# Rescheduling of the last batch, the late token path, the value tiles and two smaller spots across PE, ACT, DVE and Pool

A Trainium2 kernel in raw Bass, reviewed for correctness before it was run.

## The reference

~~~python
import numpy as np
import jax
import jax.numpy as jnp
def _softmax(x, axis=-1):
    return jax.nn.softmax(x, axis=axis)
def _gelu(x):
    return jax.nn.gelu(x, approximate=True)
def _silu(x):
    return jax.nn.silu(x)
def _sigmoid(x):
    return jax.nn.sigmoid(x)
def _layernorm(x, axis=-1, eps=1e-05):
    m = jnp.mean(x, axis=axis, keepdims=True)
    v = jnp.var(x, axis=axis, keepdims=True)
    return (x - m) / jnp.sqrt(v + eps)
def _scatter_add(tgt, idx, src, axis=0):
    return tgt.at[idx].add(src)
def _segment_sum(src, seg, n):
    return jax.ops.segment_sum(src, seg, n)
kernel_name = 'mk_xattn_ffn_d1_seqx_r4_db1f3e'
def setup_inputs(seed: int=0):
    np.random.seed(seed)
    _w = jnp.asarray
    def _rec_inputs():
        import jax
        import jax.numpy as jnp
        _rk = jax.random.key(seed)
        x = -0.000125 + 0.9999 * jax.random.normal(jax.random.fold_in(_rk, 1), (32, 112, 512), jnp.float32)
        _lenS = 112 - jax.random.randint(jax.random.fold_in(_rk, 7), (32,), 0, max(1, 112 // 4) + 1, jnp.int32)
        _lenS2 = 375 - jax.random.randint(jax.random.fold_in(_rk, 8), (32,), 0, max(1, 375 // 4) + 1, jnp.int32)
        _ctx_2048P = jax.random.normal(jax.random.fold_in(_rk, 11), (32, 16, 512), jnp.float32)
        _ctx_2048c = jax.random.dirichlet(jax.random.fold_in(_rk, 511), 0.3 * jnp.ones((16,), jnp.float32), (32, 375))
        _ctx_2048t = jnp.einsum('bsk,bkd->bsd', _ctx_2048c, _ctx_2048P)
        _ctx_2048t = _ctx_2048t * jax.lax.rsqrt(jnp.mean(jnp.square(_ctx_2048t)) + 1e-12) * 0.953939
        ctx_2048 = 1.72703e-05 + 1.00003 * (_ctx_2048t + 0.3 * jax.random.normal(jax.random.fold_in(_rk, 611), (32, 375, 512), jnp.float32))
        return (x, ctx_2048)
    x, ctx_2048 = _rec_inputs()
    def _L0_xattn_setup():
        import jax, jax.numpy as jnp
        import numpy as np
        DIM = 512
        NH = 16
        HD = DIM // NH
        EPS = 1e-06
        IMG_LEN = 257
        def rms_norm(x, w, eps=EPS):
            xf = x.astype(jnp.float32)
            y = xf * jax.lax.rsqrt(jnp.mean(xf * xf, axis=-1, keepdims=True) + eps)
            return y.astype(x.dtype) * w
        def linear(x, w, b):
            return jnp.einsum('blc,oc->blo', x, w) + b
        def attention(q, k, v):
            scale = 1.0 / jnp.sqrt(jnp.asarray(HD, q.dtype))
            scores = jnp.einsum('bqhd,bkhd->bhqk', q, k) * scale
            probs = jax.nn.softmax(scores, axis=-1)
            return jnp.einsum('bhqk,bkhd->bqhd', probs, v)
        key = jax.random.key(seed)
        ks = jax.random.split(key, 12)
        B, L = (2, 2048)
        s = 0.02
        inp = {'x': jax.random.normal(ks[0], (B, L, DIM), jnp.float32), 'context': jax.random.normal(ks[1], (B, 769, DIM), jnp.float32), 'q_w': jax.random.normal(ks[2], (DIM, DIM), jnp.float32) * s, 'q_b': jnp.zeros((DIM,), jnp.float32), 'k_w': jax.random.normal(ks[3], (DIM, DIM), jnp.float32) * s, 'k_b': jnp.zeros((DIM,), jnp.float32), 'v_w': jax.random.normal(ks[4], (DIM, DIM), jnp.float32) * s, 'v_b': jnp.zeros((DIM,), jnp.float32), 'k_img_w': jax.random.normal(ks[5], (DIM, DIM), jnp.float32) * s, 'k_img_b': jnp.zeros((DIM,), jnp.float32), 'v_img_w': jax.random.normal(ks[6], (DIM, DIM), jnp.float32) * s, 'v_img_b': jnp.zeros((DIM,), jnp.float32), 'o_w': jax.random.normal(ks[7], (DIM, DIM), jnp.float32) * s, 'o_b': jnp.zeros((DIM,), jnp.float32), 'norm_q_w': jnp.ones((DIM,), jnp.float32), 'norm_k_w': jnp.ones((DIM,), jnp.float32), 'norm_k_img_w': jnp.ones((DIM,), jnp.float32)}
        return inp
    _L0_xattn_all = _L0_xattn_setup()
    _L0_xattn_in = {k: v for k, v in _L0_xattn_all.items() if k in ('q_w', 'q_b', 'k_w', 'k_b', 'v_w', 'v_b', 'k_img_w', 'k_img_b', 'v_img_w', 'v_img_b', 'o_w', 'o_b', 'norm_q_w', 'norm_k_w', 'norm_k_img_w')}
    del _L0_xattn_all
    def _L0_ffn_setup():
        import jax, jax.numpy as jnp
        import numpy as np
        CAPACITY = 0.125
        HEAD_DIM = 128
        N_HEADS = 16
        N_KV_HEADS = 8
        ROPE_THETA = 10000.0
        EPS = 1e-06
        def _rms_norm(x, w):
            return x * jax.lax.rsqrt(jnp.mean(x * x, axis=-1, keepdims=True) + EPS) * w
        def _rotate_half(t):
            h = t.shape[-1] // 2
            return jnp.concatenate([-t[..., h:], t[..., :h]], axis=-1)
        key = jax.random.key(seed)
        ks = jax.random.split(key, 12)
        B, T, D = (4, 1024, 512)
        I = 2048
        s = 0.02
        return {'hidden_states': jax.random.normal(ks[0], (B, T, D), jnp.float32), 'w_router': jax.random.normal(ks[1], (D,), jnp.float32) * s, 'wq': jax.random.normal(ks[2], (D, N_HEADS * HEAD_DIM), jnp.float32) * s, 'bq': jnp.zeros((N_HEADS * HEAD_DIM,), jnp.float32), 'wk': jax.random.normal(ks[3], (D, N_KV_HEADS * HEAD_DIM), jnp.float32) * s, 'bk': jnp.zeros((N_KV_HEADS * HEAD_DIM,), jnp.float32), 'wv': jax.random.normal(ks[4], (D, N_KV_HEADS * HEAD_DIM), jnp.float32) * s, 'bv': jnp.zeros((N_KV_HEADS * HEAD_DIM,), jnp.float32), 'wo': jax.random.normal(ks[5], (N_HEADS * HEAD_DIM, D), jnp.float32) * s, 'w_gate': jax.random.normal(ks[6], (D, I), jnp.float32) * s, 'w_up': jax.random.normal(ks[7], (D, I), jnp.float32) * s, 'w_down': jax.random.normal(ks[8], (I, D), jnp.float32) * s, 'ln1_w': jnp.ones((D,), jnp.float32), 'ln2_w': jnp.ones((D,), jnp.float32)}
    _L0_ffn_all = _L0_ffn_setup()
    _L0_ffn_in = {k: v for k, v in _L0_ffn_all.items() if k in ('w_router', 'wq', 'bq', 'wk', 'bk', 'wv', 'bv', 'wo', 'w_gate', 'w_up', 'w_down', 'ln1_w', 'ln2_w')}
    del _L0_ffn_all
    return {'x': x, 'ctx_2048': ctx_2048, 'L0_xattn_q_w': _L0_xattn_in['q_w'], 'L0_xattn_q_b': _L0_xattn_in['q_b'], 'L0_xattn_k_w': _L0_xattn_in['k_w'], 'L0_xattn_k_b': _L0_xattn_in['k_b'], 'L0_xattn_v_w': _L0_xattn_in['v_w'], 'L0_xattn_v_b': _L0_xattn_in['v_b'], 'L0_xattn_k_img_w': _L0_xattn_in['k_img_w'], 'L0_xattn_k_img_b': _L0_xattn_in['k_img_b'], 'L0_xattn_v_img_w': _L0_xattn_in['v_img_w'], 'L0_xattn_v_img_b': _L0_xattn_in['v_img_b'], 'L0_xattn_o_w': _L0_xattn_in['o_w'], 'L0_xattn_o_b': _L0_xattn_in['o_b'], 'L0_xattn_norm_q_w': _L0_xattn_in['norm_q_w'], 'L0_xattn_norm_k_w': _L0_xattn_in['norm_k_w'], 'L0_xattn_norm_k_img_w': _L0_xattn_in['norm_k_img_w'], 'L0_ffn_w_router': _L0_ffn_in['w_router'], 'L0_ffn_wq': _L0_ffn_in['wq'], 'L0_ffn_bq': _L0_ffn_in['bq'], 'L0_ffn_wk': _L0_ffn_in['wk'], 'L0_ffn_bk': _L0_ffn_in['bk'], 'L0_ffn_wv': _L0_ffn_in['wv'], 'L0_ffn_bv': _L0_ffn_in['bv'], 'L0_ffn_wo': _L0_ffn_in['wo'], 'L0_ffn_w_gate': _L0_ffn_in['w_gate'], 'L0_ffn_w_up': _L0_ffn_in['w_up'], 'L0_ffn_w_down': _L0_ffn_in['w_down'], 'L0_ffn_ln1_w': _L0_ffn_in['ln1_w'], 'L0_ffn_ln2_w': _L0_ffn_in['ln2_w']}
def reference(x, ctx_2048, L0_xattn_q_w, L0_xattn_q_b, L0_xattn_k_w, L0_xattn_k_b, L0_xattn_v_w, L0_xattn_v_b, L0_xattn_k_img_w, L0_xattn_k_img_b, L0_xattn_v_img_w, L0_xattn_v_img_b, L0_xattn_o_w, L0_xattn_o_b, L0_xattn_norm_q_w, L0_xattn_norm_k_w, L0_xattn_norm_k_img_w, L0_ffn_w_router, L0_ffn_wq, L0_ffn_bq, L0_ffn_wk, L0_ffn_bk, L0_ffn_wv, L0_ffn_bv, L0_ffn_wo, L0_ffn_w_gate, L0_ffn_w_up, L0_ffn_w_down, L0_ffn_ln1_w, L0_ffn_ln2_w):
    import jax
    import jax.numpy as jnp
    def _L0_xattn_ref(x, context, q_w, q_b, k_w, k_b, v_w, v_b, k_img_w, k_img_b, v_img_w, v_img_b, o_w, o_b, norm_q_w, norm_k_w, norm_k_img_w):
        import jax, jax.numpy as jnp
        import numpy as np
        DIM = 512
        NH = 16
        HD = DIM // NH
        EPS = 1e-06
        IMG_LEN = 257
        def rms_norm(x, w, eps=EPS):
            xf = x.astype(jnp.float32)
            y = xf * jax.lax.rsqrt(jnp.mean(xf * xf, axis=-1, keepdims=True) + eps)
            return y.astype(x.dtype) * w
        def linear(x, w, b):
            return jnp.einsum('blc,oc->blo', x, w) + b
        def attention(q, k, v):
            scale = 1.0 / jnp.sqrt(jnp.asarray(HD, q.dtype))
            scores = jnp.einsum('bqhd,bkhd->bhqk', q, k) * scale
            probs = jax.nn.softmax(scores, axis=-1)
            return jnp.einsum('bhqk,bkhd->bqhd', probs, v)
        B, L, _ = x.shape
        ctx_img = context[:, :IMG_LEN]
        ctx_txt = context[:, IMG_LEN:]
        q = rms_norm(linear(x, q_w, q_b), norm_q_w).reshape(B, L, NH, HD)
        k = rms_norm(linear(ctx_txt, k_w, k_b), norm_k_w).reshape(B, -1, NH, HD)
        v = linear(ctx_txt, v_w, v_b).reshape(B, -1, NH, HD)
        k_img = rms_norm(linear(ctx_img, k_img_w, k_img_b), norm_k_img_w).reshape(B, -1, NH, HD)
        v_img = linear(ctx_img, v_img_w, v_img_b).reshape(B, -1, NH, HD)
        img_x = attention(q, k_img, v_img)
        txt_x = attention(q, k, v)
        out = (txt_x + img_x).reshape(B, L, DIM)
        return linear(out, o_w, o_b)
    def _L0_ffn_ref(hidden_states, w_router, wq, bq, wk, bk, wv, bv, wo, w_gate, w_up, w_down, ln1_w, ln2_w):
        import jax, jax.numpy as jnp
        import numpy as np
        CAPACITY = 0.125
        HEAD_DIM = 128
        N_HEADS = 16
        N_KV_HEADS = 8
        ROPE_THETA = 10000.0
        EPS = 1e-06
        def _rms_norm(x, w):
            return x * jax.lax.rsqrt(jnp.mean(x * x, axis=-1, keepdims=True) + EPS) * w
        def _rotate_half(t):
            h = t.shape[-1] // 2
            return jnp.concatenate([-t[..., h:], t[..., :h]], axis=-1)
        B, T, D = hidden_states.shape
        k = max(1, int(T * CAPACITY))
        scores = jnp.einsum('btd,d->bt', hidden_states, w_router)
        _, idx = jax.lax.top_k(scores, k)
        idx = jnp.sort(idx, axis=-1)
        b = jnp.arange(B)[:, None]
        sel = hidden_states[b, idx]
        sel_scores = scores[b, idx]
        S = B * k
        x = sel.reshape(S, D)
        pos = idx.reshape(S)
        inv_freq = 1.0 / ROPE_THETA ** (jnp.arange(0, HEAD_DIM, 2, dtype=jnp.float32) / HEAD_DIM)
        ang = pos.astype(jnp.float32)[:, None] * inv_freq
        cos = jnp.concatenate([jnp.cos(ang), jnp.cos(ang)], axis=-1)[:, None, :]
        sin = jnp.concatenate([jnp.sin(ang), jnp.sin(ang)], axis=-1)[:, None, :]
        h = _rms_norm(x, ln1_w)
        q = (h @ wq + bq).reshape(S, N_HEADS, HEAD_DIM)
        kk = (h @ wk + bk).reshape(S, N_KV_HEADS, HEAD_DIM)
        v = (h @ wv + bv).reshape(S, N_KV_HEADS, HEAD_DIM)
        q = q * cos + _rotate_half(q) * sin
        kk = kk * cos + _rotate_half(kk) * sin
        rep = N_HEADS // N_KV_HEADS
        kk = jnp.repeat(kk, rep, axis=1)
        v = jnp.repeat(v, rep, axis=1)
        att = jnp.einsum('shd,thd->hst', q, kk) / np.sqrt(HEAD_DIM)
        causal = jnp.tril(jnp.ones((S, S), bool))
        att = jnp.where(causal[None], att, jnp.finfo(att.dtype).min)
        att = jax.nn.softmax(att, axis=-1)
        attn_out = jnp.einsum('hst,thd->shd', att, v).reshape(S, N_HEADS * HEAD_DIM) @ wo
        x1 = x + attn_out
        h2 = _rms_norm(x1, ln2_w)
        mlp = jax.nn.silu(h2 @ w_gate) * (h2 @ w_up) @ w_down
        processed = x1 + mlp
        gate = jax.nn.sigmoid(sel_scores).reshape(S, 1)
        gated = gate * processed + (1.0 - gate) * x
        output = hidden_states.at[b, idx].set(gated.reshape(B, k, D))
        return output
    x = x + _L0_xattn_ref(_layernorm(x, axis=-1), ctx_2048, L0_xattn_q_w, L0_xattn_q_b, L0_xattn_k_w, L0_xattn_k_b, L0_xattn_v_w, L0_xattn_v_b, L0_xattn_k_img_w, L0_xattn_k_img_b, L0_xattn_v_img_w, L0_xattn_v_img_b, L0_xattn_o_w, L0_xattn_o_b, L0_xattn_norm_q_w, L0_xattn_norm_k_w, L0_xattn_norm_k_img_w)
    x = x + _L0_ffn_ref(_layernorm(x, axis=-1), L0_ffn_w_router, L0_ffn_wq, L0_ffn_bq, L0_ffn_wk, L0_ffn_bk, L0_ffn_wv, L0_ffn_bv, L0_ffn_wo, L0_ffn_w_gate, L0_ffn_w_up, L0_ffn_w_down, L0_ffn_ln1_w, L0_ffn_ln2_w)
    return x
_drawn_inputs = setup_inputs
def setup_inputs(seed=0):
    import zlib
    import numpy as np
    out = dict(_drawn_inputs(seed))
    spreads = {'L0_xattn_q_b': (0.0, 0.617),
     'L0_xattn_k_b': (0.0, 0.8),
     'L0_xattn_v_b': (0.0, 0.1),
     'L0_xattn_k_img_b': (0.0, 0.8),
     'L0_xattn_v_img_b': (0.0, 0.1),
     'L0_xattn_o_b': (0.0, 0.1),
     'L0_xattn_norm_q_w': (1.0, 0.6),
     'L0_xattn_norm_k_w': (1.0, 0.6),
     'L0_xattn_norm_k_img_w': (1.0, 0.6),
     'L0_ffn_bq': (0.0, 0.8),
     'L0_ffn_bk': (0.0, 0.8),
     'L0_ffn_bv': (0.0, 0.675),
     'L0_ffn_ln1_w': (1.0, 0.6),
     'L0_ffn_ln2_w': (1.0, 0.6)}
    factors = {'L0_ffn_w_router': 2.905,
     'L0_ffn_wq': 8.0,
     'L0_ffn_wk': 8.0,
     'L0_ffn_wv': 4.977,
     'L0_ffn_wo': 3.75,
     'L0_ffn_w_gate': 4.47,
     'L0_ffn_w_up': 4.384,
     'L0_ffn_w_down': 4.396}
    for name, (base, spread) in spreads.items():
        noise = np.random.default_rng([zlib.crc32(name.encode()), seed]).standard_normal(out[name].shape)
        drawn = base * np.exp(spread * noise) if base else spread * noise
        out[name] = jnp.asarray(drawn.astype(out[name].dtype))
    for name, factor in factors.items():
        out[name] = (out[name] * factor).astype(out[name].dtype)
    return out
~~~

## The kernel before

This version passed the check below.

Parts that the change does not touch are left out, as marked.

~~~python
from contextlib import ExitStack
import concourse.bass as bass
from concourse import mybir
ACT = mybir.ActivationFunctionType
ALU = mybir.AluOpType
AX = mybir.AxisListType
F32 = mybir.dt.float32
F32R = mybir.dt.float32r
BF16 = mybir.dt.bfloat16
B, L, D = 32, 112, 512
IMG, CTX = 257, 375
TXT = CTX - IMG
NH, HD = 16, 32
P = 128
KC = D // P
GH = P // HD
NG = NH // GH
IMG_MAIN = IMG - 1
TAIL = TXT
NKEY = CTX + 1
CHUNK_C = TXT + 1
CTXC = TXT + IMG_MAIN
TOK_ROWS = (L, TXT, P, P)
KEY_AT = (None, 0, TAIL + 1, TAIL + 1 + P)
LN_EPS, RMS_EPS = 1e-5, 1e-6
SCALE = HD ** -0.5
NT = B * L // P
CTX_PARTS = (slice(0, TXT), slice(TXT, CTXC))
CHUNKS = [(0, CHUNK_C), (CHUNK_C, P), (CHUNK_C + P, P)]
TOPK = max(1, int(L * 0.125))
S = B * TOPK
NC = S // L
BPC = B // NC
FH, FKV, FD = 16, 8, 128
FF = 2048
FC = FF // P
FSCALE = FD ** -0.5
HALF = FD // 2
LAG = 3
WARM = 16
MASKED = -1e30
FAR = 1000.0
EARLY = NC - 1
EARLY_B = EARLY * BPC
RANK_BANK = (None, 6, 0)
HEADS = [*range(FH, FH + FKV), *range(FH)]
NHEAD = FH + FKV
AMONG = LAG + 1
VALUE_TILES = [(half, c) for half in range(2) for c in range(EARLY)] + [(half, EARLY) for half in range(2)]
def build(nc, t, out):
    with ExitStack() as ctx:
        def sb(name, shape, dt=F32):
            return ctx.enter_context(nc.sbuf_tensor(name, shape, dt))
        def sem(name):
            return ctx.enter_context(nc.semaphore(name))
        ps = ctx.enter_context(nc.psum_tensor("ps", [P, 8, 512], F32))
        bank0, bank1 = ps[:, 0, :], ps[:, 1, :]
        vtail_dram = nc.dram_tensor("vtail_dram", (B, D), F32, kind="Internal").ap()
        q_dram = nc.dram_tensor("q_dram", (P, KC, B * L), F32, kind="Internal").ap()
        xh_dram = nc.dram_tensor("xh_dram", (B * L, 2 * D), F32, kind="Internal").ap()
# ... lines 61 to 80 left out
        def p1(name, shape, dt=F32):
            return phase1.enter_context(nc.sbuf_tensor(name, shape, dt))
        W = ["q", "k", "k_img", "v_img", "v", "o"]
# ... lines 84 to 102 left out
        cos_tab, sin_tab = (under_qT.enter_context(nc.sbuf_tensor(n, [L, P], F32)) for n in ("cos_tab", "sin_tab"))
        normed_last = under_qT.enter_context(nc.sbuf_tensor("normed_last", [L, D], F32))
# ... lines 105 to 112 left out
        def qp(name, shape, dt=F32):
            return q_phase.enter_context(nc.sbuf_tensor(name, shape, dt))
# ... lines 115 to 165 left out
        ring = [raw_weights.enter_context(nc.sbuf_tensor(f"ring{j}", [P, 4 * FF], F32)) for j in range(3)]
        raw_weights.close()
        over_v_img = ExitStack()
        over_v_img.enter_context(nc.sbuf_tensor("ring_front", [P, 6 * FF], F32))
        x_last = over_v_img.enter_context(nc.sbuf_tensor("x_last", [L, D], F32))
# ... lines 171 to 183 left out
        wo_hi = over_bv.enter_context(nc.sbuf_tensor("wo_hi", [P, 2, D], F32R))
# ... lines 185 to 189 left out
        over_hT = under_hT.enter_context(nc.sbuf_tensor("over_hT", [P, KC, S], F32))
# ... lines 191 to 193 left out
        hT_lo = over_normed.enter_context(nc.sbuf_tensor("hT_lo", [P, KC, S], F32R))
# ... lines 195 to 197 left out
        gate_junk = under_cos.enter_context(nc.sbuf_tensor("gate_junk", [L, D], F32))
# ... lines 199 to 202 left out
        qT = qk.enter_context(nc.sbuf_tensor("qT", [P, FH, S], F32))
        kT = qk.enter_context(nc.sbuf_tensor("kT", [P, FKV, S], F32))
        qk.close()
        over_q = ExitStack()
        attn_hi = over_q.enter_context(nc.sbuf_tensor("attn_hi", [P, FH, S], F32R))
        over_q.close()
        mlp = ExitStack()
        m_prod = mlp.enter_context(nc.sbuf_tensor("m_prod", [P, 2, S], F32))
        m_hi = mlp.enter_context(nc.sbuf_tensor("m_hi", [P, 3, S], F32R))
        m_lo = mlp.enter_context(nc.sbuf_tensor("m_lo", [P, 3, S], F32R))
        down_hi = mlp.enter_context(nc.sbuf_tensor("down_hi", [P, 4, D], F32R))
        rstd_row = mlp.enter_context(nc.sbuf_tensor("rstd_row", [P, S], F32))
        root_row = mlp.enter_context(nc.sbuf_tensor("root_row", [P, S], F32))
        mlp.enter_context(nc.sbuf_tensor("mlp_gap", [P, FH * S - 10 * S - 4 * D], F32))
        gate_up_hi = mlp.enter_context(nc.sbuf_tensor("gate_up_hi", [P, 3, 2, KC, P], F32R))
# ... lines 218 to 220 left out
        mid_raw = over_vals.enter_context(nc.sbuf_tensor("mid_raw", [P, KC, S], F32))
        mid_sq = over_vals.enter_context(nc.sbuf_tensor("mid_sq", [P, KC, S], F32))
# ... lines 223 to 233 left out
        attn_lo = over_cos_k.enter_context(nc.sbuf_tensor("attn_lo", [P, 2, S], F32R))
        over_cos_k.close()
        rotated = over_cos_k.enter_context(nc.sbuf_tensor("rotated", [P, 2, S], F32))
# ... lines 237 to 255 left out
        q_bias_loaded, q_loaded = sem("q_bias_loaded"), sem("q_loaded")
        b0_full, b0_done, b1_full, b1_done = sem("b0_full"), sem("b0_done"), sem("b1_full"), sem("b1_done")
        mean_full, xT_lo_done = sem("mean_full"), sem("xT_lo_done")
        sq_done, rms_inv = sem("sq_done"), sem("rms_inv")
# ... lines 260 to 276 left out
        ring_loaded = [sem(f"ring_loaded{j}") for j in range(3)]
        rank_step, rank_done, chosen_ready, before_full, hot_ready = sem("rank_step"), sem("rank_done"), sem("chosen_ready"), sem("before_full"), sem("hot_ready")
        tok_full, tok_ready, rope_full, rope_ready = sem("tok_full"), sem("tok_ready"), sem("rope_full"), sem("rope_ready")
        gathered = [sem(f"gathered{c}") for c in range(NC)]
        sums_ready, root_ready, rstd_ready, normed_ready = sem("sums_ready"), sem("root_ready"), sem("rstd_ready"), sem("normed_ready")
        hT_full, hT_ready = sem("hT_full"), sem("hT_ready")
        head_full, head_read, head_ready = sem("head_full"), sem("head_read"), sem("head_ready")
        val_full, val_ready = sem("val_full"), sem("val_ready")
# ... lines 285 to 300 left out
        def key_slot(n, k):
            if k == 2:
                return b1_full, b1_done, bank1, 3 * n - 1 if not isinstance(n, int) or n else 0
            return b0_full, b0_done, bank0, 4 * n + k // 2
        def value_slot(n, k):
            if k == 1:
                return b1_full, b1_done, bank1, 3 * n if not isinstance(n, int) or n else 1
            return b0_full, b0_done, bank0, 4 * n + 2 + k // 2
        def o_slot(i):
            return 3 * i + 4 if not isinstance(i, int) or i < B - 1 else 3 * B - 1
# ... lines 311 to 318 left out
        PIECES = 2 * len(W)
        PIECE_AT = {5 * j // 2: j + 2 for j in range(PIECES - 2)}
# ... lines 321 to 327 left out
        def _(sp):
# ... lines 329 to 354 left out
            def pre():
# ... lines 356 to 370 left out
                for k in range(NT + 2):
                    if k + 4 < NT:
                        sp.wait_ge(xT_lo_done, k + 1)
                        sp.wait_ge(ln1_step, 2 * k + 1)
                        load_x(k + 4)
                    if k in PIECE_AT:
                        sp.wait_ge(piece_hi, 2 * PIECE_AT[k] - 2)
                        sp.wait_ge(piece_lo, PIECE_AT[k] - 1)
                        load_piece(PIECE_AT[k])
                    if k == 9:
                        load_rows(((nq_row, "norm_q_w"), (w_txt[:], "norm_k_w"), (w_img[:], "norm_k_img_w")), norms_loaded)
# ... lines 382 to 454 left out
        def _(pool):
# ... lines 456 to 493 left out
            def pre():
                nc.gpsimd.memset(ident[:], 0.0)
                nc.gpsimd.memset(later[:], 1.0).then_inc(consts_zeroed, 1)
                pool.wait_ge(consts_zeroed, 1)
                nc.gpsimd.affine_select(out=ident[:], in_=ident[:], compare_op=ALU.not_equal, fill=1.0, base=0,
                                        pattern=[[-1, P]], channel_multiplier=1)
                nc.gpsimd.affine_select(out=later[:], in_=later[:], compare_op=ALU.is_ge, fill=0.0, base=-1,
                                        pattern=[[1, L]], channel_multiplier=-1)
                nc.gpsimd.memset(top[0][:], 0.0)
# ... lines 503 to 515 left out
                for k in range(NT + 1):
# ... lines 517 to 527 left out
                    if k == 25:
# ... lines 529 to 531 left out
                        pool.wait_ge(consts2, 1)
                        nc.gpsimd.affine_select(out=causal[:], in_=causal[:], compare_op=ALU.is_ge, fill=MASKED, base=0,
                                                pattern=[[-1, L]], channel_multiplier=1)
                        nc.gpsimd.affine_select(out=ident_bf[:], in_=ident_bf[:], compare_op=ALU.not_equal, fill=1.0, base=0,
                                                pattern=[[-1, L]], channel_multiplier=1).then_inc(consts2, 1)
                for k in range(1, 4):
# ... lines 538 to 604 left out
            pool.wait_ge(tok_ready, 2)
            pool.wait_ge(xh_stored, 16 * B)
            gather(EARLY)
            weights_lo(1)
            token_roots(slice(EARLY, NC), 2)
            pool.wait_ge(normed_ready, NC)
            weights_lo(2)
            weights_lo(3)
            def rotate(t_):
                pool.wait_ge(head_read, t_ + 1)
                h = HEADS[t_]
                dst = qT[:, h, :] if h < FH else kT[:, h - FH, :]
                nc.gpsimd.tensor_tensor(dst, dst, rotated_half(t_), ALU.add).then_inc(head_ready, 1)
            for t_ in range(NHEAD):
                if t_ + 4 < NHEAD:
                    weights_lo(t_ + 4)
                rotate(t_)
            for h in range(FH):
                pool.wait_ge(w_hi_done, FH + FKV + 2 + h + 1)
                nc.gpsimd.tensor_tensor(wo_lo[:, h, :], wo[:, h, :], wo_hi[:, h % 2].bitcast(F32), ALU.subtract).then_inc(w_lo_done, 1)
            def half_rest(j, e):
                pool.wait_ge(gate_up_hi_done, 2 * j + e + 1)
                w, lo = ((w_gate, w_gate_lo), (w_up, w_up_lo))[e]
                cols = slice(j * P, (j + 1) * P)
                nc.gpsimd.tensor_tensor(lo[:, :, cols], w[:, :, cols], gate_up_hi[:, j % 3, e].bitcast(F32), ALU.subtract).then_inc(gate_up_lo_done, 1)
            def gate_up_rest(j):
                half_rest(j, 0)
                half_rest(j, 1)
            gate_up_rest(0)
            gate_up_rest(1)
            half_rest(2, 0)
            pool.wait_ge(sums_ready, NC + 1)
            nc.gpsimd.tensor_tensor(rstd[:], sums[:], neg_half[0:L].to_broadcast([L, NC]), ALU.pow).then_inc(rstd_ready, 1)
            pool.wait_ge(rstd_ready, 3)
            nc.gpsimd.tensor_tensor(sums[:], sums[:], pos_half[0:L].to_broadcast([L, NC]), ALU.pow).then_inc(root_ready, 1)
            half_rest(2, 1)
            pool.wait_ge(silu_step, 1)
            for j in range(FC):
                if 0 < j < FC - 2:
                    gate_up_rest(j + 2)
                pool.wait_ge(down_hi_done, j + 1)
                nc.gpsimd.tensor_tensor(w_down_lo[:, j, :], w_down[:, j, :], down_hi[:, j % 4].bitcast(F32), ALU.subtract).then_inc(down_lo_done, 1)
                if 3 <= j < 3 + KC:
                    pool.wait_ge(row_ready, 2)
                    pool.wait_ge(mid_squared, KC)
                    nc.gpsimd.tensor_tensor(mid_raw[:, j - 3, :], mid_raw[:, j - 3, :], root_row[:], ALU.mult).then_inc(mid_scaled, 1)
            for c in range(NC):
                pool.wait_ge(final_ready, c + 1)
                nc.gpsimd.indirect_dma_start(out.rearrange("b l d -> (b l) d"), bass.IndirectOffsetOnAxis(ap=tok[:, c:c + 1], axis=0),
                                             keep[:, c], None).then_inc(scattered, 16)
            pool.wait_ge(scattered, 16 * NC)
        @block.scalar
        def _(act):
            def split_ctx(n, part):
                cols = CTX_PARTS[part]
                if part == 0:
                    act.wait_ge(ctx_loaded, 16 * n + 16)
                nc.scalar.activation(ctx_hi[:, :, cols], ctx_raw[:, :, cols], ACT.Copy).then_inc(ctx_hi_done, 1)
            def x_hi(t_):
                act.wait_ge(x_loaded[t_ % 4], 32 * (t_ // 4) + 32 if t_ else 16)
                if t_ >= 2:
                    act.wait_ge(qp_full, t_ - 1)
                nc.scalar.activation(xT_hi[t_ % 2][:], xc[t_ % 4], ACT.Copy).then_inc(xT_hi_done, 1)
            def q_squares(t_):
                act.wait_ge(qp_done, t_ + 1)
                if t_:
# ... lines 671 to 715 left out
                act.wait_ge(full, slot + 1)
                if not isinstance(n, int) or n:
                    act.wait_ge(pv_full, 4 * n)
                nc.scalar.activation(dst[:], bank, ACT.Copy).then_inc(done, 1)
            def value_text(i):
                act.wait_ge(b0_full, 4 * i + 4)
                nc.scalar.activation(v_txt[0:TXT], bank0[0:TXT], ACT.Copy).then_inc(b0_done, 1)
            def o_hi(i):
                act.wait_ge(pv_done, 4 * i + 4)
                nc.scalar.activation(oT_hi[:], oT, ACT.Copy).then_inc(oT_hi_done, 1)
            def pre():
                def query_piece(c):
                    act.wait_ge(centred, c + 1)
                    nc.scalar.activation(w_hi["q"][:, c, :], stage[:, c // 2, D * (c % 2):D * (c % 2) + D], ACT.Copy).then_inc(piece_hi, 1)
                def piece(j):
                    act.wait_ge(piece_loaded[j % 2], 16 * (j // 2) + 16)
                    nc.scalar.activation(w_hi[W[j // 2]][:, 2 * (j % 2):2 * (j % 2) + 2, :],
                                         stage[:, j % 2, :].rearrange("p (c o) -> p c o", c=2), ACT.Copy).then_inc(piece_hi, 2)
                by_segment = pick_rows[:].rearrange("p (g s) -> p g s", s=2)
                x_hi(0)
                for c in range(KC):
                    query_piece(c)
                act.wait_ge(consts_ready, 1)
                for k in range(NT + 1):
                    if k + 1 < NT:
                        x_hi(k + 1)
                    if k:
                        q_squares(k - 1)
                    if k >= 2:
                        q_copy(k - 2)
                    if k:
                        q_scale(k - 1)
                    if k - 3 in PIECE_AT:
                        piece(PIECE_AT[k - 3])
                    if k == 12:
                        act.wait_ge(pick_loaded, 16)
                        nc.scalar.activation(pick_c[:, :, 0:TXT], by_segment[:, :, 0:1].to_broadcast([P, NG, TXT]), ACT.Copy)
                        nc.scalar.activation(pick_c[:, :, TXT:CHUNK_C], by_segment[:, :, 1:2], ACT.Copy)
                    if k == 14:
                        nc.scalar.activation(pick_img[:], by_segment[:, :, 1:2].to_broadcast([P, NG, P]), ACT.Copy).then_inc(pick_ready, 1)
                    if k == 18:
                        act.wait_ge(tails_loaded, 16)
                        nc.scalar.activation(k_tail_hi[:], ctx_tail, ACT.Copy).then_inc(tail_split, 1)
                    if k in (22, 24):
                        split_ctx(0, k // 2 - 11)
                squares(0, 1)
                q_copy(NT - 1)
                squares(0, 2)
                squares(0, 3)
                act.wait_ge(pro_done, 1)
                act.wait_ge(sq_done, 3)
                nc.scalar.activation(sq_junk[0:B, 0:D], tail_proj, ACT.Square, scale=D ** -0.5, accum_out=sq_sum[0:B, 4:5]).then_inc(tail_step, 1)
                act.wait_ge(consts_ready, 3)
                split_kq(0)
                value_image(0, 0)
            def body(i, n, m, p):
                value_image(i, 1)
                if p is not None:
                    o_hi(p)
                else:
                    act.wait_ge(consts_ready, 3)
                value_text(i)
                split_ctx(n, 0)
                split_ctx(n, 1)
# ... lines 780 to 789 left out
                value_image(n, 0)
            def o_hi_part(i, g):
                act.wait_ge(pv_done, 4 * i + g + 1)
                nc.scalar.activation(oT_hi[:, g], oT[:, g], ACT.Copy).then_inc(oT_hi_done, 1)
# ... lines 794 to 800 left out
                    act.wait_ge(sums_ready, c)
                nc.scalar.activation(tok_junk[:], xh_sel[:, c, 1], ACT.Square, accum_out=sums[:, c:c + 1]).then_inc(sums_ready, 1)
            def token_normed(c):
                nc.scalar.activation(normed[:, c], xh_sel[:, c, 1], ACT.Copy, scale=rstd[:, c:c + 1]).then_inc(normed_ready, 1)
            def hT_early(kc):
                act.wait_ge(hT_full, kc + 1)
                at = FH + FKV + kc
                nc.scalar.activation(hT_hi[:, kc, 0:EARLY * L], ps[:, 2 + kc, 0:EARLY * L], ACT.Copy, scale=fvec[:, at:at + 1]).then_inc(hT_hi_done, 1)
            def last(i, p):
                value_image(i, 1)
                o_hi(p)
                value_weights_hi(0)
                value_weights_hi(1)
                token_squares(0)
                turn_top(i, 0)
                turn_top(i, 1)
                token_squares(1)
                exps(i, 0)
                value_text(i)
                token_squares(2)
                exps(i, 1)
                exps(i, 2)
                o_hi_part(i, 0)
                act.wait_ge(rstd_ready, 1)
                token_normed(0)
                exps(i, 3)
                o_hi_part(i, 1)
                token_normed(1)
                token_normed(2)
                act.wait_ge(fvec_loaded, 16)
                hT_early(0)
                o_hi_part(i, 2)
                for kc in range(1, KC):
                    hT_early(kc)
                o_hi_part(i, 3)
            over_batches(act, pre, body, last)
            def weights_hi(t_):
                act.wait_ge(*((ring_loaded[1], 16) if t_ < FKV else (ring_loaded[0], 32)))
                if t_ == 0:
                    act.wait_ge(b1_full, o_slot(B - 1) + 1)
                if t_ >= 4:
                    act.wait_ge(head_full, t_ - 3)
                w, _, hi = head_weights(t_)
                nc.scalar.activation(hi, w, ACT.Copy).then_inc(w_hi_done, 1)
            for h in range(4):
                weights_hi(h)
            act.wait_ge(rope_full, 2)
            for k, table in enumerate((cos, sin)):
                nc.scalar.activation(table[:], ps[:, 6 + k, 0:S], ACT.Copy).then_inc(rope_ready, 1)
            for k, table in enumerate((cos_k, sin_k)):
                nc.scalar.activation(table[:], ps[:, 6 + k, 0:S], ACT.Copy, scale=FSCALE).then_inc(rope_ready, 1)
            for kc in range(KC):
                at = FH + FKV + kc
                act.wait_ge(hT_full, KC + 2 * (kc // 2) + 2)
                nc.scalar.activation(hT_hi[:, kc, EARLY * L:S], ps[:, kc // 2, L * (kc % 2):L * (kc % 2 + 1)], ACT.Copy,
                                     scale=fvec[:, at:at + 1]).then_inc(hT_hi_done, 1)
            for h in range(4, FH + FKV):
                weights_hi(h)
            act.wait_ge(val_ready, 2 * NC)
            act.wait_ge(ring_loaded[2], 16)
            def turn_evac(k):
                c = k % NC
                act.wait_ge(pT_full, k + 1)
                h = k // NC
                if c == 0 and h >= 2:
# ... lines 866 to 941 left out
        def _(dve):
# ... lines 943 to 979 left out
            def add_tail(i, g):
                dve.wait_ge(img_summed, 4 * i + g + 1)
                last_rows = slice(P - HD, CHUNK_C)
                nc.vector.scalar_tensor_tensor(prob_img[last_rows, g % 2], prob[last_rows, g % 2, 0, :], ones_last[last_rows, 0:1],
                                               prob_img[last_rows, g % 2], ALU.mult, ALU.add).then_inc(tail_added, 1)
            def normalise(i, g):
                dve.wait_ge(pv_full, 4 * i + g + 1)
                bank = ps[:, 6 + g % 2, 0:4 * L].rearrange("p (k q) -> p k q", k=4)
# ... lines 988 to 1001 left out
            def ln2(p):
# ... lines 1003 to 1006 left out
                nc.vector.bn_aggr(ln2_mv[:], ln2_stats[:]).then_inc(ln2_step, 1)
            def ranks(q):
                dve.wait_ge(score_turned, q + 1)
                score_row = ps[0:L, 7, 2 * L:3 * L]
                nc.vector.scalar_tensor_tensor(equal, score_row, score_now[:], later[:], ALU.is_equal, ALU.mult).then_inc(rank_step, 1)
                dve.wait_ge(rank_step, q + 1)
                nc.vector.scalar_tensor_tensor(equal, score_row, score_now[:], equal, ALU.is_ge, ALU.subtract,
                                               accum_out=rank[:, bass.ds(q, 1)]).then_inc(rank_done, 1)
            def score(p):
                dve.wait_ge(h_ready, p + 1)
# ... lines 1017 to 1019 left out
            def pre():
                def piece(j):
                    dve.wait_ge(piece_hi, 2 * j + 2)
                    c2 = slice(2 * (j % 2), 2 * (j % 2) + 2)
# ... lines 1024 to 1030 left out
                for c in range(KC):
                    centre(c)
                piece(0)
                piece(1)
                x_rest(1)
                ln1(0)
# ... lines 1037 to 1041 left out
                for k in range(1, NT):
                    if 1 < k < NT - 1:
                        x_rest(k + 1)
                    if k + 2 < NT:
                        ln1(k + 2)
                    if k - 4 in PIECE_AT:
                        piece(PIECE_AT[k - 4])
                    if k == 14:
                        dve.wait_ge(norms_loaded, 16 * 3)
# ... lines 1051 to 1083 left out
            def choose(rows, turn):
                dve.wait_ge(rank_done, rows.stop)
                nc.vector.tensor_scalar(chosen[:, rows], rank[:, rows], TOPK + 0.5, None, ALU.is_lt).then_inc(chosen_ready, 1)
            def place(rows, turn):
# ... lines 1088 to 1097 left out
            def body(i, n, m, p):
# ... lines 1099 to 1126 left out
                if p is not None:
                    ranks(p)
                normalise(i, 0)
                add_tail(i, 1)
                scale_k(n, 3)
                normalise(i, 1)
                add_tail(i, 2)
                add_tail(i, 3)
                normalise(i, 2)
                tail_keys(n)
                normalise(i, 3)
            def o_rest_part(i, g):
                dve.wait_ge(oT_hi_done, i + g + 1)
                nc.vector.tensor_tensor(oT_lo[:, g], oT[:, g], oT_hi[:, g].bitcast(F32), ALU.subtract).then_inc(oT_lo_done, 1)
            def hT_rest(kc):
                at = FH + FKV + kc
                dve.wait_ge(hT_hi_done, kc + 1)
                nc.vector.scalar_tensor_tensor(hT_lo[:, kc, 0:EARLY * L], ps[:, 2 + kc, 0:EARLY * L], fvec[:, at:at + 1],
                                               hT_hi[:, kc, 0:EARLY * L].bitcast(F32), ALU.mult, ALU.subtract).then_inc(hT_ready, 1)
            def last(i, p):
                group_max(i, 0)
                o_rest(p)
                group_max(i, 1)
                group_max(i, 2)
                add_residual(p)
                group_max(i, 3)
                ln2(p)
                score(p)
                normalise(i, 0)
                normalise(i, 1)
                o_rest_part(i, 0)
                o_rest_part(i, 1)
                normalise(i, 2)
                o_rest_part(i, 2)
                normalise(i, 3)
                o_rest_part(i, 3)
                ranks(p)
                dve.wait_ge(fvec_loaded, 16)
                hT_rest(0)
                hT_rest(1)
            over_batches(dve, pre, body, last)
            dve.wait_ge(b1_full, o_slot(B - 1) + 1)
            dve.wait_ge(xres_ready, B)
            dve.wait_ge(xh_stored, 16 * (B - 1))
            dve.wait_ge(out_ready, B - 1)
            nc.vector.tensor_tensor(xh[:, 0], bank1[0:L], x_last[:], ALU.add).then_inc(b1_done, 1)
            ln2(B - 1)
            hT_rest(2)
            hT_rest(3)
            def add_value_bias(m):
                half, c = VALUE_TILES[m]
                cols = slice(512 * half, 512 * half + 512)
                dve.wait_ge(val_full, m + 1)
                nc.vector.tensor_tensor(vals[:, c, cols], ps[0:L, 2 + m % 4, :], bv_row[:, cols], ALU.add).then_inc(val_ready, 1)
            dve.wait_ge(fvec_loaded, 32)
            score(B - 1)
            add_value_bias(0)
            ranks(B - 1)
            choose(slice(EARLY_B, B), 2)
            place(slice(EARLY_B, B), 2)
            tokens(slice(EARLY, NC), 2)
            add_value_bias(1)
            add_value_bias(2)
            dve.wait_ge(gathered[EARLY], 16)
            nc.vector.scalar_tensor_tensor(normed_last[:], xh_sel[:, EARLY, 1], 1.0, xh_sel[:, EARLY, 1], ALU.mult, ALU.mult,
                                           accum_out=sums[:, EARLY:NC]).then_inc(sums_ready, 1)
            add_value_bias(3)
            dve.wait_ge(rstd_ready, 2)
            nc.vector.tensor_scalar(normed_last[:], xh_sel[:, EARLY, 1], rstd[:, EARLY:NC], None, ALU.mult).then_inc(normed_ready, 1)
            add_value_bias(4)
            for kc in range(KC):
                at = FH + FKV + kc
                dve.wait_ge(hT_hi_done, KC + 2 * (kc // 2) + 2)
                nc.vector.scalar_tensor_tensor(hT_lo[:, kc, EARLY * L:S], ps[:, kc // 2, L * (kc % 2):L * (kc % 2 + 1)], fvec[:, at:at + 1],
                                               hT_hi[:, kc, EARLY * L:S].bitcast(F32), ALU.mult, ALU.subtract).then_inc(hT_ready, 1)
            for m in range(5, 2 * NC):
                add_value_bias(m)
            dve.wait_ge(rope_ready, 4)
            dve.wait_ge(out_stored, 16 * B + 16)
            def rope(t_, parts=range(3)):
                if 0 in parts:
                    dve.wait_ge(head_full, t_ + 1)
                    if t_ >= 4:
                        dve.wait_ge(head_ready, t_ - 3 if t_ < NHEAD - AMONG else t_ - 1)
                h = HEADS[t_]
                head, bias = ps[:, t_ % 2, 0:S], fvec[:, h:h + 1]
                dst = qT[:, h, :] if h < FH else kT[:, h - FH, :]
                c_, s_ = (cos, sin) if h < FH else (cos_k, sin_k)
                r = rotated_half(t_)
                if 0 in parts:
                    nc.vector.scalar_tensor_tensor(r[0:HALF], head[HALF:P], bias[HALF:P], s_[HALF:P], ALU.add, ALU.mult)
                if 1 in parts:
                    nc.vector.scalar_tensor_tensor(r[HALF:P], head[0:HALF], bias[0:HALF], s_[0:HALF], ALU.add, ALU.mult)
                if 2 in parts:
                    nc.vector.scalar_tensor_tensor(dst, head, bias, c_[:], ALU.add, ALU.mult).then_inc(head_read, 1)
            for t_ in range(NHEAD - AMONG):
                rope(t_)
            def scale_probs(k):
                c = k % NC
                dve.wait_ge(prob_ready, k + 1)
# ... lines 1227 to 1320 left out
        def _(pe):
# ... lines 1322 to 1432 left out
            def weighted_values(i, g, n):
                pe.wait_ge(exp_done, 8 * i + 2 * g + 2)
                if g == 0:
                    pe.wait_ge(vtail_loaded, 16 * i + 16)
                    pe.wait_ge(b0_done, 4 * i + 4)
                    pe.wait_ge(b1_done, value_slot(i, 1)[3] + 1)
                if g >= 2:
# ... lines 1440 to 1496 left out
            def body(i, n, m, p):
# ... lines 1498 to 1527 left out
                if p is not None:
                    pe.wait_ge(rank_done, i)
                weighted_values(i, 1, n)
                scores_T(i, 3)
# ... lines 1532 to 1537 left out
            def output_part(i, g):
# ... lines 1539 to 1542 left out
                if g == KC - 1:
                    made.then_inc(b1_full, 1)
            def fill(bank, turns):
                for _ in range(turns):
                    nc.tensor.transpose(ps[:, bank, 0:P], ident[:], ident[:])
            def last(i, p):
                scores(i, 0)
                values(i, 2, range(0, 2))
                scores(i, 1)
                output(p, range(0, 2))
                scores(i, 2)
                pe.wait_ge(pv_done, 4 * i)
                turn_top(i, 0)
                output(p, range(2, 4))
                scores(i, 3)
                values(i, 2, range(2, 4))
                turn_top(i, 1)
                scores_T(i, 0)
                pe.wait_ge(b1_done, o_slot(p) + 1)
                fill(1, 10)
                scores_T(i, 1)
                weighted_values(i, 0, None)
                scores_T(i, 2)
                weighted_values(i, 1, None)
                scores_T(i, 3)
                weighted_values(i, 2, None)
                weighted_values(i, 3, None)
                output_part(i, 0)
                output_part(i, 1)
                pe.wait_ge(normed_ready, EARLY)
                for kc in range(KC):
                    for c in range(EARLY):
                        made = nc.tensor.transpose(ps[:, 2 + kc, c * L:(c + 1) * L], normed[:, c, kc * P:(kc + 1) * P], ident[0:L, 0:L])
                    made.then_inc(hT_full, 1)
                output_part(i, 2)
                pe.wait_ge(b0_done, 4 * i + 4)
                fill(0, 6)
                pe.wait_ge(pv_done, 4 * i + 4)
                turn_score(p)
                output_part(i, 3)
            over_batches(pe, pre, body, last)
            def value_tile(m, chunks=range(KC)):
                half, c = VALUE_TILES[m]
                if 0 in chunks:
                    pe.wait_ge(w_lo_done, half + 1)
                    if m >= 4:
                        pe.wait_ge(val_ready, m - 3)
                cols, w_cols = slice(c * L, (c + 1) * L), slice(512 * half, 512 * half + 512)
                for kc in chunks:
                    if m in (0, 2 * EARLY):
                        pe.wait_ge(hT_ready, KC * (m > 0) + kc + 1)
                    made = mm3(ps[0:L, 2 + m % 4, :], hT_hi[:, kc, cols], hT_lo[:, kc, cols], wv_hi[:, kc, w_cols], wv_lo[:, kc, w_cols],
                               kc == 0, kc == KC - 1)
                if KC - 1 in chunks:
                    made.then_inc(val_full, 1)
            first, second = range(0, 2), range(2, 4)
            value_tile(0)
            value_tile(1, first)
            turn_score(B - 1)
            value_tile(1, second)
            count_before(slice(EARLY_B, B), 2)
            value_tile(2, range(0, 1))
            find_tokens(range(EARLY, NC), 2)
            value_tile(2, range(1, KC))
            pe.wait_ge(rope_loaded, 32)
            pe.wait_ge(rank_done, B)
            for k, table in enumerate((cos_tab, sin_tab)):
                nc.tensor.matmul(ps[:, 6 + k, 0:S], table[:], hot, start=True, stop=True).then_inc(rope_full, 1)
            value_tile(3)
            value_tile(4, first)
            pe.wait_ge(normed_ready, NC)
            for kc in range(KC):
                made = nc.tensor.transpose(ps[:, kc // 2, L * (kc % 2):L * (kc % 2 + 1)], normed_last[:, kc * P:(kc + 1) * P], ident[0:L, 0:L])
                if kc % 2:
                    made.then_inc(hT_full, 2)
            value_tile(4, second)
            value_tile(5, first)
            value_tile(5, second)
            value_tile(6)
            value_tile(7)
            def project_head(t_):
                pe.wait_ge(w_lo_done, t_ + 3)
                if t_ >= 2:
                    pe.wait_ge(head_read, t_ - 1)
                _, lo, hi = head_weights(t_)
                for kc in range(KC):
                    made = mm3(ps[:, t_ % 2, 0:S], hi[:, kc, :], lo[:, kc, :], hT_hi[:, kc, :], hT_lo[:, kc, :], kc == 0, kc == KC - 1)
                made.then_inc(head_full, 1)
            for t_ in range(NHEAD - AMONG):
                project_head(t_)
            pe.wait_ge(val_ready, 2 * NC)
            def att(k):
                h, c = k // NC, k % NC
                if c == 0:
                    pe.wait_ge(head_ready, FKV + h + 1)
                if k >= 2:
                    pe.wait_ge(prob_ready, k - 1)
                o_ = ps[0:L, 4 + k % 2, 0:(c + 1) * L]
                nc.tensor.matmul(o_, qT[:, h, c * L:(c + 1) * L], kT[:, h // 2, 0:(c + 1) * L], start=True, stop=False)
                nc.tensor.matmul(o_[:, c * L:(c + 1) * L], ident_bf[:], causal[:], start=False, stop=True).then_inc(att_full, 1)
            def turn_probs(k):
                c = k % NC
                pe.wait_ge(prob_scaled, k + 1)
                if k:
                    pe.wait_ge(pT_ready, k)
                for b in range(c + 1):
                    last = nc.tensor.transpose(ps[0:L, 6, b * L:(b + 1) * L], prob2[:, k % (LAG + 1), b * L:(b + 1) * L], ident[0:L, 0:L])
# ... lines 1650 to 1675 left out
            for k in range(FH * NC):
# ... lines 1677 to 1685 left out
                elif k == FH * NC - 2:
                    output_T(FH - 3, first)
            weigh(FH - 2)
            turn_probs(FH * NC - 3)
# ... lines 1690 to 1692 left out
            turn_probs(FH * NC - 1)
            output_T(FH - 2, first)
            weigh(FH - 1)
            output_T(FH - 2, second)
            output_T(FH - 1)
            def down(j):
# ... lines 1699 to 1753 left out
def kernel(**inputs):
# ... lines 1755 to 1793 left out
    for k, v in arrays.items():
        feeds[f"in_{k}_dram"] = v
        t[k] = nc.dram_tensor(f"in_{k}_dram", v.shape, mybir.dt.from_np(v.dtype), kind="ExternalInput").ap()
    out = nc.dram_tensor("out_dram", (B, L, D), F32, kind="ExternalOutput").ap()
# ... lines 1798 to 1801 left out
~~~

## The change

The change reorders work around the hand-over from cross-attention to the FFN so that engines wait less on each other. DVE defers the ranking of batch B-2 until the transposed activations are split, ACT evacuates the last attention groups earlier among the scalings of the transposes, and PE drops a filler burst and interleaves later value tiles with the token search. Explicit waits on `hT_full` and `rank_done` replace orderings that the old position of the ranking supplied. Weight splitting in the prologue and ahead of the MLP is also moved by a step.

~~~diff
--- before.py
+++ after.py
@@ -631,14 +631,13 @@
                 half_rest(j, 0)
                 half_rest(j, 1)
             gate_up_rest(0)
             gate_up_rest(1)
-            half_rest(2, 0)
             pool.wait_ge(sums_ready, NC + 1)
             nc.gpsimd.tensor_tensor(rstd[:], sums[:], neg_half[0:L].to_broadcast([L, NC]), ALU.pow).then_inc(rstd_ready, 1)
             pool.wait_ge(rstd_ready, 3)
             nc.gpsimd.tensor_tensor(sums[:], sums[:], pos_half[0:L].to_broadcast([L, NC]), ALU.pow).then_inc(root_ready, 1)
-            half_rest(2, 1)
+            gate_up_rest(2)
             pool.wait_ge(silu_step, 1)
             for j in range(FC):
                 if 0 < j < FC - 2:
                     gate_up_rest(j + 2)
@@ -742,12 +741,12 @@
                     if k:
                         q_squares(k - 1)
                     if k >= 2:
                         q_copy(k - 2)
+                    if k - 3 in PIECE_AT:
+                        piece(PIECE_AT[k - 3])
                     if k:
                         q_scale(k - 1)
-                    if k - 3 in PIECE_AT:
-                        piece(PIECE_AT[k - 3])
                     if k == 12:
                         act.wait_ge(pick_loaded, 16)
                         nc.scalar.activation(pick_c[:, :, 0:TXT], by_segment[:, :, 0:1].to_broadcast([P, NG, TXT]), ACT.Copy)
                         nc.scalar.activation(pick_c[:, :, TXT:CHUNK_C], by_segment[:, :, 1:2], ACT.Copy)
@@ -827,13 +826,13 @@
                 o_hi_part(i, 1)
                 token_normed(1)
                 token_normed(2)
                 act.wait_ge(fvec_loaded, 16)
+                o_hi_part(i, 2)
                 hT_early(0)
-                o_hi_part(i, 2)
+                o_hi_part(i, 3)
                 for kc in range(1, KC):
                     hT_early(kc)
-                o_hi_part(i, 3)
             over_batches(act, pre, body, last)
             def weights_hi(t_):
                 act.wait_ge(*((ring_loaded[1], 16) if t_ < FKV else (ring_loaded[0], 32)))
                 if t_ == 0:
@@ -1156,13 +1155,13 @@
                 normalise(i, 1)
                 o_rest_part(i, 0)
                 o_rest_part(i, 1)
                 normalise(i, 2)
+                normalise(i, 3)
                 o_rest_part(i, 2)
-                normalise(i, 3)
                 o_rest_part(i, 3)
-                ranks(p)
                 dve.wait_ge(fvec_loaded, 16)
+                dve.wait_ge(hT_full, KC)
                 hT_rest(0)
                 hT_rest(1)
             over_batches(dve, pre, body, last)
             dve.wait_ge(b1_full, o_slot(B - 1) + 1)
@@ -1172,14 +1171,16 @@
             nc.vector.tensor_tensor(xh[:, 0], bank1[0:L], x_last[:], ALU.add).then_inc(b1_done, 1)
             ln2(B - 1)
             hT_rest(2)
             hT_rest(3)
+            ranks(B - 2)
             def add_value_bias(m):
                 half, c = VALUE_TILES[m]
                 cols = slice(512 * half, 512 * half + 512)
                 dve.wait_ge(val_full, m + 1)
                 nc.vector.tensor_tensor(vals[:, c, cols], ps[0:L, 2 + m % 4, :], bv_row[:, cols], ALU.add).then_inc(val_ready, 1)
             dve.wait_ge(fvec_loaded, 32)
+            dve.wait_ge(rank_done, B - 1)
             score(B - 1)
             add_value_bias(0)
             ranks(B - 1)
             choose(slice(EARLY_B, B), 2)
@@ -1189,11 +1190,11 @@
             add_value_bias(2)
             dve.wait_ge(gathered[EARLY], 16)
             nc.vector.scalar_tensor_tensor(normed_last[:], xh_sel[:, EARLY, 1], 1.0, xh_sel[:, EARLY, 1], ALU.mult, ALU.mult,
                                            accum_out=sums[:, EARLY:NC]).then_inc(sums_ready, 1)
-            add_value_bias(3)
             dve.wait_ge(rstd_ready, 2)
             nc.vector.tensor_scalar(normed_last[:], xh_sel[:, EARLY, 1], rstd[:, EARLY:NC], None, ALU.mult).then_inc(normed_ready, 1)
+            add_value_bias(3)
             add_value_bias(4)
             for kc in range(KC):
                 at = FH + FKV + kc
                 dve.wait_ge(hT_hi_done, KC + 2 * (kc // 2) + 2)
@@ -1574,10 +1575,8 @@
                     for c in range(EARLY):
                         made = nc.tensor.transpose(ps[:, 2 + kc, c * L:(c + 1) * L], normed[:, c, kc * P:(kc + 1) * P], ident[0:L, 0:L])
                     made.then_inc(hT_full, 1)
                 output_part(i, 2)
-                pe.wait_ge(b0_done, 4 * i + 4)
-                fill(0, 6)
                 pe.wait_ge(pv_done, 4 * i + 4)
                 turn_score(p)
                 output_part(i, 3)
             over_batches(pe, pre, body, last)
@@ -1596,28 +1595,28 @@
                 if KC - 1 in chunks:
                     made.then_inc(val_full, 1)
             first, second = range(0, 2), range(2, 4)
             value_tile(0)
-            value_tile(1, first)
+            value_tile(1)
+            value_tile(2, range(0, 1))
             turn_score(B - 1)
-            value_tile(1, second)
+            value_tile(2, range(1, 3))
             count_before(slice(EARLY_B, B), 2)
-            value_tile(2, range(0, 1))
+            value_tile(2, range(3, KC))
+            value_tile(3, range(0, 1))
             find_tokens(range(EARLY, NC), 2)
-            value_tile(2, range(1, KC))
+            value_tile(3, range(1, KC))
             pe.wait_ge(rope_loaded, 32)
             pe.wait_ge(rank_done, B)
             for k, table in enumerate((cos_tab, sin_tab)):
                 nc.tensor.matmul(ps[:, 6 + k, 0:S], table[:], hot, start=True, stop=True).then_inc(rope_full, 1)
-            value_tile(3)
-            value_tile(4, first)
+            value_tile(4)
+            value_tile(5, first)
             pe.wait_ge(normed_ready, NC)
             for kc in range(KC):
                 made = nc.tensor.transpose(ps[:, kc // 2, L * (kc % 2):L * (kc % 2 + 1)], normed_last[:, kc * P:(kc + 1) * P], ident[0:L, 0:L])
                 if kc % 2:
                     made.then_inc(hT_full, 2)
-            value_tile(4, second)
-            value_tile(5, first)
             value_tile(5, second)
             value_tile(6)
             value_tile(7)
             def project_head(t_):
~~~

## The check

The check is the build for the chip, then a run in the instruction-level simulator with its race detector on. The run must end, and the outputs must be finite and agree with the reference within bounds. The ways it can end:

A. it passes
B. a data race: two accesses to the same memory (SBUF, PSUM or DRAM) that nothing orders, a PSUM bank conflict among them
C. a semaphore race: a wait that different increments can meet, or an increment or clear that is not ordered with a wait and can change what the wait sees
D. deadlock or hang: instructions wait on each other for ever, whether the build finds the cycle, the simulator stops, or the run times out
E. NaN or inf turns up in an output or on the way
F. wrong values: finite, but they differ from the reference by more than the check allows
G. a read of memory that was never written or still holds another tile's data, or an access out of bounds
H. the build refuses the kernel: no space, an operand or instruction that the hardware rules do not allow, or a check of the builder such as low-precision accumulation
I. the chip stops the program with an error

## The review, before the run

**Ranking of batch 30, moved past `hT_rest(3)`.** This deserves the least trust, because the old `ranks(p)` waited on `score_turned` 31 and so carried ordering for what followed it.
- `hT_lo` is allocated through `over_normed`, so `hT_rest(0)` presumably overwrites `normed`, which PE is still transposing. Previously `score_turned` covered this, since `turn_score(p)` follows all the transposes. Now `dve.wait_ge(hT_full, KC)` covers it. PE increments once per `kc` on the last of three transposes, so 4 means every read of `normed` has ended.
- `score(B - 1)` overwrites `score_now`, which `ranks(30)` reads. `dve.wait_ge(rank_done, B - 1)` asks for 31, and `ranks(0..30)` give exactly 31.
- Bank 7: `turn_score(31)` rewrites the score row. It needs the score of batch 31, which DVE issues only after that wait, so the read by `ranks(30)` is finished. The rope matmuls into banks 6 and 7 still wait for `rank_done` B.
- `equal` and `rank` are used again by `ranks(31)`, so they are still live at the new place.
- No cycle is visible. Before `ranks(30)`, DVE needs `b1_full` 96, and PE reaches it through `turn_score(30)`, whose score DVE issued long before.

**Attention tail.** DVE runs `normalise(3)` before `o_rest_part(2)`. It needs `pv_full` 128, and PE issues `weighted_values(i, 3)` before any `output_part`. Adjacent normalises of opposite parity already occur for groups 0 and 1. `o_rest_part(31, 2)` waits for `oT_hi_done` 34: 31 whole batches plus the third part. ACT `o_hi_part(2)` and `(3)` need only `pv_done`. `hT_early(0)` needs PE past `output_part(1)`, whose operands are already produced.

**Removed fill.** `weighted_values(i, 0)` already waits for `b0_done` at `4 * i + 4`, so bank 0 was free before. No later code reads what the fill wrote.

**Value tiles.** Tiles 0 to 3 use banks 2 to 5. Tile 0 waits for `hT_ready` 1 to 4, so all four banks are drained before tile 1. Split chunks cover 0, 1–2, 3 and 0, 1–3, so each tile gets one start, one stop and one `val_full`. The work between these split chunks uses banks 0 and 7. Tiles 4 and 5 wait for `val_ready` 1 and 2, both supplied before DVE blocks on the late transposes. Tiles 6 and 7 wait for 3 and 4, supplied before the late split.

**New dependency.** `value_tile(3, range(0, 1))` precedes `find_tokens` and needs `w_lo_done` 2. The first weight split in Pool's visible code after `tok_ready` 2 is `weights_lo(1)`, the fourth increment by `project_head`'s `t_ + 3`. Both value halves are therefore earlier and there is no loop.

**Weaker implications.** `val_full` 4 no longer implies the rope matmuls, and `val_full` 5 no longer implies the late transposes. The tables and `normed_last` lie under `qT`, which lives alongside `vals` and `hT_lo`. The placement of `hot` is hidden. It was already live during writes to `vals`, so an overlap is unlikely.

**`normed_last`.** It is written twice on DVE, still separated by `rstd_ready` 2, which needs `sums_ready` from the first write.

**Prologue.** The ACT `piece` now precedes `q_scale(k - 1)`. Its load was issued at SP step k-3 and needs DVE step k-4 at most, so it cannot depend on that scale. `piece_hi` totals are unchanged.

**Pool.** `half_rest(2, 0)` runs after the root. Slot 2 of `gate_up_hi` is held until `mlp_full` 3, which PE raises only after its wait for `gate_up_lo_done`, and slots 0 and 1 are released earlier. The visible chain to `sums_ready` 5 does not need it.

**Numerics, shapes, dtypes.** No operand or accumulation order inside a tile changed.

Chances: A 89%, B 5%, C 1%, D 3%, E 0.4%, F 0.7%, G 0.4%, H 0.4%, I 0.1%.

Forecast: A

## The result

The version passed the check. It also gave the right result on a Trainium2 chip.

## An earlier try

An earlier version of this change failed with a data race:

~~~text
RaceCondition: Single-core race (core 0)
WRITE(hT_lo) without proper synchronization with prior op READ(normed) which is PE instruction #9850, but this WRITE is only synchronized with PE instructions through #9849.
Prior Instruction I-6591 :  PE Matmult out=[dt.float32@ps_set+1536:[[4096, 128], [1, 112]]] in=[dt.float32@ident_set:[[128, 112], [1, 112]], dt.float32@normed_set+128:[[2048, 112], [1, 128]]] start_tensor_calc=True stop_tensor_calc=True is_transpose=True tile_size=(128, 128) tile_position=(0, 0) 
Current Instruction I-3295 : DVE TensorScalarPtr wait:S[hT_hi_done]>=1 out=[dt.float32r@hT_lo_set:[[1792, 128], [1, 336]]] in=[dt.float32@ps_set+1024:[[4096, 128], [1, 336]], dt.float32@fvec_set+24:[[32, 128], [1, 1]], dt.float32@hT_hi_set:[[1792, 128], [1, 336]]] op0=AluOpType.mult reverse0=False op1=AluOpType.subtract reverse1=False apply_transpose=False is_tensor_scalar_addr=False is_scalar_tensor_tensor=True is_tensor_tensor_scan=False negate_second_output=False  update:S[hT_ready]++1
~~~

From that version to this one:

~~~diff
--- before.py
+++ after.py
@@ -1154,36 +1154,38 @@
                 normalise(i, 0)
                 normalise(i, 1)
                 o_rest_part(i, 0)
                 o_rest_part(i, 1)
                 normalise(i, 2)
                 normalise(i, 3)
                 o_rest_part(i, 2)
                 o_rest_part(i, 3)
                 dve.wait_ge(fvec_loaded, 16)
+                dve.wait_ge(hT_full, KC)
                 hT_rest(0)
                 hT_rest(1)
             over_batches(dve, pre, body, last)
             dve.wait_ge(b1_full, o_slot(B - 1) + 1)
             dve.wait_ge(xres_ready, B)
             dve.wait_ge(xh_stored, 16 * (B - 1))
             dve.wait_ge(out_ready, B - 1)
             nc.vector.tensor_tensor(xh[:, 0], bank1[0:L], x_last[:], ALU.add).then_inc(b1_done, 1)
             ln2(B - 1)
             hT_rest(2)
             hT_rest(3)
             ranks(B - 2)
             def add_value_bias(m):
                 half, c = VALUE_TILES[m]
                 cols = slice(512 * half, 512 * half + 512)
                 dve.wait_ge(val_full, m + 1)
                 nc.vector.tensor_tensor(vals[:, c, cols], ps[0:L, 2 + m % 4, :], bv_row[:, cols], ALU.add).then_inc(val_ready, 1)
             dve.wait_ge(fvec_loaded, 32)
+            dve.wait_ge(rank_done, B - 1)
             score(B - 1)
             add_value_bias(0)
             ranks(B - 1)
             choose(slice(EARLY_B, B), 2)
             place(slice(EARLY_B, B), 2)
             tokens(slice(EARLY, NC), 2)
             add_value_bias(1)
             add_value_bias(2)
             dve.wait_ge(gathered[EARLY], 16)
~~~

## Which parts matter

Each of these was run through the same check:

- the change without its part at lines 1160 to 1176 (from `o_rest_part(i, 2)`) of the kernel before: passed the check
- the change without its part at lines 1182 to 1196 (from `score(B - 1)`) of the kernel before: failed with a data race ("RaceCondition: Single-core race (core 0) / WRITE(score_now) without proper synchronization with prior op READ(score_now) which is DVE instruction #1390, but this WRITE is only synchronized with DVE instructions through #1389. / Prior Instruction I-3316 : DVE TensorScalarPtr wait:S[rank_step]>=31 out=[dt.float32@equal_set:[[112, 112], [1, 112]], dt.float32@rank_set+30:[[32, 112], [1, 1]]] in=[dt.float32@ps_set+3808:[[4096, 112], [1, 112]], dt.float32@score_now_set:[[1, 112], [1, 1]], dt.float32@equal_set:[[112, 112], [1, 112]]] op0=AluOpType.is_ge reverse")
- the change without its part at lines 1578 to 1606 (from `pe.wait_ge(b0_done, 4 * i + 4)`) of the kernel before: deadlocked ("DeadlockException: Deadlock detected! / simulate(): machine quiescent with 43 timeline(s) still parked — deadlock: /   core 0 I-1859: parked on SemWait { wait: SyncWait { sync_type: semaphore, id: 207, ant_name: Some("head_full"), wait_mode: sem_ge_imm, wait_value: Some(3), wait_reg: None }, receive_overhead_ns: 8 }")

## Why

The riskiest part is moving the ranking of batch 30 on DVE. It used to sit before `hT_rest(0)` and supplied orderings that later code needed. Two new waits replace them, and the printed failures bear directly on both.

**`hT_lo` over `normed`.** The earlier try lacked `dve.wait_ge(hT_full, KC)` and raced. The write printed there reads `ps_set+1024` (bank 2) and waits for `hT_hi_done` 1, so it is `hT_rest(0)`. The PE read goes to `ps_set+1536` (bank 3) from `normed_set+128`, so it is the transpose with `kc` 1 and `c` 0. `hT_hi_done` 1 comes from `hT_early(0)`, which waits only for `hT_full` 1, and that covers only the three transposes of `kc` 0. PE increments `hT_full` once per `kc`, so the value 4 ends all twelve reads.

The old `ranks(p)` gave the same order through `score_turned`, because `turn_score(p)` stands after the transposes on PE. The run that kept `ranks(p)` in place, without the `hT_full` wait, passed, which fits. A smaller wait value was not run.

**`score_now`.** With the ranking now after `hT_rest(3)`, `score(B - 1)` follows it closely. The part of lines 1182 to 1196 holds `dve.wait_ge(rank_done, B - 1)` and the move of `add_value_bias(3)`. Without it the check reports a write of `score_now` against a read whose output is `rank_set+30` and whose wait is `rank_step` 31. That read is the second instruction of `ranks(30)`. `add_value_bias(3)` comes later in code than the reported write, so the missing wait accounts for the race.

Its first instruction increments `rank_step`, so the second's wait proves only the first complete. `rank_done` reaches 31 only when the second of `ranks(30)` is done. The same wait also orders `equal` before `ranks(31)` writes it again.

**Bank 7.** The message places the score row at 3808 = 7 × 512 + 2 × 112. `turn_score(p)` still waits for `pv_done` 128, so `normalise(i, 3)` has read the bank. The row survives until `turn_score(B - 1)`, which needs a score that DVE issues only after `rank_done` 31.

**Value tiles.** Eight tiles raise `val_full` eight times and DVE adds eight biases. Restoring only lines 1578 to 1606 deadlocked, but that mixed program contains no `value_tile(3)`: the old call after the rope tables is gone and the new ones are undone. The visible code explains the stop as follows.
- PE has issued seven tiles. It goes on through `project_head(0)` and `project_head(1)`, and `project_head(2)` waits for `head_read` 1.
- DVE stands earlier in its own order, at `add_value_bias(7)`, waiting for `val_full` 8, and never reaches `rope(0)`, which raises `head_read`.
- ACT's `weights_hi(6)` waits for `head_full` 3, which matches the parked wait, although the message names no engine.

DVE therefore waits for an increment that PE never issues, PE waits for DVE, and ACT waits for PE. This run says nothing about keeping the `fill`, or about the old tile order as a whole.

**Not isolated by any run.** The ACT reorderings, the Pool move of `half_rest(2, 0)` and the removal of the `fill` have only passing runs that contain all of them. By reading, `weighted_values(i, 0)` already waits for `b0_done` at `4 * i + 4`, so dropping the second wait loses no order. A slip that would break the tiles is putting `add_value_bias(5)` before the `normed_last` scaling. Tile 5 ends after PE's wait for `normed_ready` `NC`, so the two engines would wait on each other (not run).

## On a chip

The version is reported right on a Trainium2 chip, but how many runs that covers is not shown. The Trainium skill, page "PSUM — Partial Sum Buffer", says that two engines in one bank and quadrant at the same time raise an error and can return wrong data. A clean pass therefore rests in part on the semaphore order read above.

## The review in hindsight

The review forecast A and was right. It put least trust in the moved ranking, and two of its steps decided the matter.

The first is "Previously `score_turned` covered this", followed by the count that 4 "means every read of `normed` has ended". The earlier try raced at exactly that place. The review's "presumably overwrites `normed`" was a guess from the name `over_normed`, and the race message confirms the overlap.

The second is "`ranks(0..30)` give exactly 31" for `rank_done`. The run without that part raced on `score_now`, on the instruction that the review named as the reader.

One small gap is real. On `equal` the review says only that `ranks(31)` uses it again and that it is "still live at the new place". It does not say that `ranks(31)` rewrites it after `ranks(30)` on the same engine, nor that the `rank_done` wait orders that too. The conclusion is unaffected.

Its tile count of "one `val_full`" each is the property that the mixed run lost, and that run stopped.

## What to carry to other kernels

When a block that begins with a wait is moved later, list what that wait ordered for the instructions now ahead of it, above all where one buffer lies over another. Then put back a wait whose value covers the last reader: here `hT_full` 1 covered one `kc` and 4 covered them all. Program order on one engine did not satisfy the race detector for a rewrite of `score_now`, so count the semaphore on the last reader and not on the instruction before it. When tiles are reshuffled, count that each is still issued once, because a missing increment can show up as a deadlock.
